# A change to a kernel

A Trainium2 kernel in raw Bass. Each change is traced through the code before it is run; then its result is given, and at the end why.

## The inputs

From the reference program:

~~~python
kernel_name = 'mk_hybrid_d1_jaxref_r8_01a65c'
~~~

The reference program's inputs, by name, type and shape:

~~~text
L0_attn_a_x: float32 [2, 2048, 128]
L0_attn_b_qkv_w: float32 [128, 384]
L0_attn_b_c1: float32 []
L0_attn_b_c2: float32 []
L0_attn_b_conv1_w: float32 [4, 1, 3]
L0_attn_b_gn_g: float32 [4]
L0_attn_b_gn_b: float32 [4]
L0_attn_b_conv2_w: float32 [1, 4, 3]
L0_attn_b_conv2_b: float32 [1]
L0_attn_b_ch_w1: float32 [128, 32]
L0_attn_b_ch_b1: float32 [32]
L0_attn_b_ch_w2: float32 [32, 128]
L0_attn_b_ch_b2: float32 [128]
L0_attn_b_proj_w: float32 [128, 128]
L0_attn_b_proj_b: float32 [128]
L0_ffn_wqkv: float32 [2, 128, 1536]
L0_ffn_q_scale: float32 [2, 64]
L0_ffn_k_scale: float32 [2, 64]
L0_ffn_wo: float32 [2, 512, 128]
L0_ffn_ln_g: float32 [2, 128]
L0_ffn_ln_b: float32 [2, 128]
L0_ffn_w1: float32 [2, 128, 682]
L0_ffn_b1: float32 [2, 682]
L0_ffn_w2: float32 [2, 341, 128]
L0_ffn_b2: float32 [2, 128]
~~~

## The kernel

This version passes the check below. Parts that the changes do not touch are left out, as marked.

~~~python
from collections import namedtuple
from contextlib import ExitStack
import numpy as np
import concourse.bass as bass
from concourse import mybir
F32 = mybir.dt.float32
BF16 = mybir.dt.bfloat16
F32R = mybir.dt.float32r
ALU = mybir.AluOpType
ACT = mybir.ActivationFunctionType
AX = mybir.AxisListType
NB, N, D = 2, 2048, 128
NT = N // 128
NH, DH, W = 8, 64, 64
HID = 341
CW = [114, 114, 113]
C0 = [0, 114, 228]
CH = 512
NCH = NB * N // CH
NTT = NB * NT
EPS = 1e-5
NEG = -1e30
RQ = 4
TS = 2 * NTT
NC = 2 * NCH
UNDER = 19104
def Names(**kw):
    return namedtuple("Names", list(kw))(**kw)
class Waiter:
    def __init__(self, e):
        self.e = e
        self.stood = {}
    def wait_ge(self, sem, value):
        if value > 0 and self.stood.get(id(sem), 0) < value:
            self.stood[id(sem)] = value
            self.e.wait_ge(sem, value)
def build(nc, a, out):
    ctx = ExitStack()
    with ctx:
        def sb(name, shape, dt=F32):
            return ctx.enter_context(nc.sbuf_tensor(name, shape, dt))
        sem_names = (
            "ld_cst ld_x0 ld_x1 ld_x2 ld_x3 ld_mk ld_small ld_ffw ld_attw ld_w2 s_out "
            "end_pe end_act end_dve end_pool "
            "in_tr in_x c_dve "
            "pl_hi pl_hi_dve pl_lo_dve pl_lo_pool ln_cen ln_sq ln_var ln_ln ln_rs ln_put ln_hi ln_lo "
            "sa_tr sa_tok sa_sc sa_ex sa_hi sa_lo sa_z sa_n sa_pv sa_out "
            "w_hi w_lo w_g w_2h w_2l w_c w_1h w_1l w_bm w_bb "
            "tb_ld tr_ld tr_sc tr_st ys_l sl_hi sl_lo ys_f sf_hi sf_lo "
            "la_pj la_sq la_ss la_rn la_qn la_ta la_tc la_rp la_hi la_hp la_lo la_ht la_lt la_mx la_mr "
            "la_v la_va la_own la_past la_s la_e la_d la_rc la_ot la_ox la_oe la_po la_out la_k0 "
            "ff_cen ff_sq ff_var ff_ln ff_rs ff_nf nh_hi nh_lo ff_g ff_ev ff_ge ff_l ff_hf ff_hi ff_lo ff_m2 ff_out "
            "res wv_w wv_p wv_c wv_sq wv_dd wv_mn wv_dm wv_rd wv_sum wv_ch wv_nb wv_gm wv_ga wv_cw wv_sg wv_ex wv_v wv_bc wv_bm "
            "wv_bs wv_z wv_o wv_x wv_nx wv_pw ou_tr ou_ca ou_cp").split()
        S = Names(**{n: ctx.enter_context(nc.semaphore(n)) for n in sem_names})
        yT = sb("yT", [128, NB, N])
        HH = sb("HH", [128, NB, N], F32R)
        HL = sb("HL", [128, NB, N], F32R)
        wqh = sb("wqh", [128, 2, 3 * NH * DH], F32R)
        wql = sb("wql", [128, 2, 3 * NH * DH], F32R)
        wo = sb("wo", [128, 2, 4, D])
        w1h = sb("w1h", [128, 2, 2 * HID], F32R)
        w1l = sb("w1l", [128, 2, 2 * HID], F32R)
        w2h = sb("w2h", [114, 2, 3, D], F32R)
        w2l = sb("w2l", [114, 2, 3, D], F32R)
        wb = sb("wb", [128, 3 * D])
        wp = sb("wp", [128, D])
        cw1 = sb("cw1", [128, 32])
        cw2 = sb("cw2", [32, D])
        cst = sb("cst", [128, 7, 128])
        cenr = sb("cenr", [128, 128], F32R)
        mk = sb("mk", [128, 2, 512], BF16)
        eye = sb("eye", [128, 512], BF16)
        idb = sb("idb", [128, 128], BF16)
        qks = sb("qks", [128, 2, 2, DH])
        b1c = sb("b1c", [114, 2, 6])
        b1r = sb("b1r", [114, 2, 6])
        vec = sb("vec", [128, 64])
        cstv = sb("cstv", [128, 8])
        ident, cen, avg, sdn, sup, edn, eup = (cst[:, i, :] for i in range(7))
        eps_ap = cstv[:, 0:1]
        turns = nc.dram_tensor("turns", (128, 2, 4 * DH * NT), F32, kind="Internal").ap()
        PS = ctx.enter_context(nc.psum_tensor("PS", [128, 8, 512], F32))
        counter = [0]
        def arena(scope, shape, dt=F32, parts=128):
            counter[0] += 1
            t = scope.enter_context(nc.sbuf_tensor(f"t{counter[0]}", [parts] + list(shape), dt))
            return t[tuple(slice(None) for _ in range(len(shape) + 1))]
        x_scope = ExitStack()
        with x_scope:
            x1 = x_scope.enter_context(nc.sbuf_tensor("x1", [128, NB, N], F32))
            with ExitStack() as sc:
                B0 = Names(xtok=arena(sc, [NB * NT, D]), mkf=arena(sc, [320]))
            with ExitStack() as sc:
                BN = Names(sq=[arena(sc, [CH]) for _ in range(3)], rs=[arena(sc, [CH]) for _ in range(3)])
            with ExitStack() as sc:
                BS = Names(ntok=arena(sc, [NT, 128]), nf=[arena(sc, [128]) for _ in range(3)],
                           nh=[arena(sc, [128], F32R) for _ in range(3)], nl=[arena(sc, [128], F32R) for _ in range(3)],
                           E=[arena(sc, [1024]) for _ in range(2)], Eh=[arena(sc, [N], F32R) for _ in range(3)],
                           El=[arena(sc, [N], F32R) for _ in range(3)], zz=arena(sc, [12]), stage=arena(sc, [1536]))
            with ExitStack() as sc:
                TT = NB * NT
                BW = Names(st=arena(sc, [5, NB * NT]), dd=[arena(sc, [4, 128]) for _ in range(3)],
                           d2=[arena(sc, [4, 128]) for _ in range(3)], dm=[arena(sc, [2, 128]) for _ in range(3)],
                           ysum=arena(sc, [NCH]), w=arena(sc, [16, NB * NT]),
                           h4=arena(sc, [4, NB * NT]), h5=arena(sc, [4, NB * NT]), h6=arena(sc, [4, NB * NT]),
                           h7=arena(sc, [4, NB * NT]), sm=arena(sc, [32]), wvT=arena(sc, [128]),
                           wpc=[arena(sc, [128]) for _ in range(2)], Mf=[arena(sc, [128]) for _ in range(2)],
                           Mh=[arena(sc, [128], F32R) for _ in range(2)], Ml=[arena(sc, [128], F32R) for _ in range(2)],
                           P=[arena(sc, [CH]) for _ in range(NCH)])
            with ExitStack() as sc:
                BO = Names(ob=[arena(sc, [4, 128]) for _ in range(8)])
            with ExitStack() as sc:
                BL = Names(sq=arena(sc, [NH * 2, DH]), qn=arena(sc, [NH * 2, DH]),
                           ta=[arena(sc, [NH * 2, DH]) for _ in range(2)], qh=arena(sc, [2 * NH * DH], BF16), ql=arena(sc, [2 * NH * DH], BF16),
                           tc=arena(sc, [NH * 2, DH]),
                           ss=arena(sc, [2, 32]), H=arena(sc, [2, 4, RQ * 128 + 64], BF16),
                           L=arena(sc, [2, 4, RQ * 128 + 64], BF16), mx=[arena(sc, [8], BF16) for _ in range(2)],
                           va=[arena(sc, [NH, DH + 1]) for _ in range(2)], vs=[arena(sc, [NH, DH + 1]) for _ in range(2)],
                           PT=[arena(sc, [2, 512]) for _ in range(2)], rc=[arena(sc, [2, 4, 1]) for _ in range(2)],
                           o=arena(sc, [2, 4, DH]), ot=arena(sc, [4, 128]),
                           tb=[arena(sc, [4 * DH]) for _ in range(4)], ysl=arena(sc, [CH]), ysf=arena(sc, [CH]),
                           hf=[arena(sc, [CH]) for _ in range(2)])
                rows4 = lambda ap: ap.rearrange("p a b c -> p (a b c)")
                BM = Names(sq=[BL.PT[0][:, 0, :], BL.PT[0][:, 1, :], BL.PT[1][:, 0, :]],
                           rs=[BL.PT[1][:, 1, :], rows4(BL.o), BL.ot.rearrange("p a b -> p (a b)")])
            with ExitStack() as over:
                over.enter_context(nc.sbuf_tensor("under", [128, UNDER], F32))
                with ExitStack() as sc:
                    BR = Names(w1=arena(sc, [2, 2 * HID]), w1g=arena(sc, [2, 2 * HID]),
                               tb=[arena(sc, [4 * DH]) for _ in range(2)])
                with ExitStack() as sc:
                    BV = Names(wce=arena(sc, [258]), wceh=arena(sc, [258], F32R), wcel=arena(sc, [258], F32R))
                with ExitStack() as sc:
# ... lines 135 to 139 left out
        bc = lambda ap, n: ap.rearrange("(o n) -> o n", o=1).to_broadcast([128, n])
# ... lines 141 to 168 left out
        def halves(e, o, ah, al, bh, bl, more=False, stop=True):
            e.matmul(o, ah, bh, start=not more, stop=False, skip_group_check=True)
            e.matmul(o, ah, bl, start=False, stop=False, skip_group_check=True)
            return e.matmul(o, al, bh, start=False, stop=stop, skip_group_check=True)
        def load_sp(e):
# ... lines 174 to 178 left out
            for i, n in enumerate(("L0_ffn_q_scale", "L0_ffn_k_scale")):
                e.e.dma_start(qks[:, :, i, :],
                              a[n].rearrange("(o l) d -> o l d", o=1).to_broadcast([128, 2, DH])).then_inc(S.ld_small, 16)
# ... lines 182 to 185 left out
        def load_pe(e):
            def turn(part):
                for g in part:
                    e.wait_ge((S.ld_x0, S.ld_x1, S.ld_x2, S.ld_x3)[g // 2], 16)
                    e.wait_ge(S.in_x, g - 2 + 1)
                    for j in range(4):
                        mm = e.e.transpose(PS[:, g % 2, j * 128:(j + 1) * 128], B0.xtok[:, 4 * g + j, :], ident)
                    mm.then_inc(S.in_tr, 1)
# ... lines 194 to 196 left out
            turn(range(4))
            e.wait_ge(S.c_dve, 2)
            norm(range(1))
            turn(range(4, 6))
            norm(range(1, 2))
            turn(range(6, 8))
# ... lines 203 to 225 left out
        def load_dve(e):
            e.wait_ge(S.ld_cst, 16)
            e.e.tensor_copy(idb[:, :], ident)
# ... lines 229 to 231 left out
            def masks():
                for x in range(2):
                    e.e.tensor_copy(mk[:, x, :].rearrange("p (c k) -> p c k", k=128),
                                    B0.mkf[:, 128 * x:128 * x + 128].rearrange("p (o k) -> p o k", o=1).to_broadcast([128, 4, 128]))
                e.e.tensor_copy(eye[:, :].rearrange("p (c k) -> p c k", k=64),
                                B0.mkf[:, 256:320].rearrange("p (o k) -> p o k", o=1).to_broadcast([128, 8, 64]))
# ... lines 238 to 375 left out
        def self_attention_pe(e, stage):
            others_ended(e, stage)
            def rows(b):
                for g in range(4):
                    e.wait_ge(S.sa_out, 4 * b)
                    for j in range(4):
                        t = 4 * g + j
                        mm = e.e.transpose(PS[:, 4 + g, j * 128:(j + 1) * 128], yT[:, b, t * 128:(t + 1) * 128], ident)
                    mm.then_inc(S.sa_tr, 1)
            for b in range(NB):
                for m in range(NT + 2):
                    if m == 1:
                        rows(b)
                    for h in range(2):
                        if m < NT:
# ... lines 391 to 393 left out
                            for j in range(2):
                                ms = slice(m * 128, (m + 1) * 128)
                                ns = slice((2 * h + j) * 512, (2 * h + j + 1) * 512)
                                mm = halves(e.e, PS[:, 2 * h + j, :], HH[:, b, ms], HL[:, b, ms], HH[:, b, ns], HL[:, b, ns])
                            mm.then_inc(S.sa_sc, 1)
                        if m >= 2:
# ... lines 400 to 405 left out
                            for j in (2 * h, 2 * h + 1):
# ... lines 407 to 410 left out
                                mm = e.e.matmul(o, BS.nl[k], BS.Eh[k][:, js], start=False, stop=(q == NT - 1))
                            if h == 1:
                                mm.then_inc(S.sa_pv, 1)
# ... lines 414 to 478 left out
        def self_attention_pool(e, stage):
            others_ended(e, stage)
            def scale_turns(l):
                for p in range(NT * l, NT * l + NT):
                    tb = BR.tb[p % 2].rearrange("p (c x) -> p c x", c=2)
                    e.wait_ge(S.tr_ld, 16 * (p + 1))
                    e.e.tensor_tensor(tb, tb, qks[:, l, :, :].rearrange("p a b -> p (a b)")[:, None, :]
                                      .to_broadcast([128, 2, 2 * DH]), ALU.mult).then_inc(S.tr_sc, 1)
# ... lines 487 to 493 left out
            for l in range(2):
                e.e.tensor_tensor(BR.w1g[:, l, :], BR.w1[:, l, :], vec[:, l:l + 1].to_broadcast([128, 2 * HID]),
# ... lines 496 to 541 left out
        def layers_sp(e, stage, u, k):
# ... lines 543 to 559 left out
            def shift_half(p):
# ... lines 561 to 563 left out
                e.wait_ge(S.la_out, hi(TS - 4 + 2 * h + 1) + 1)
                e.e.dma_start(BL.ysl[0:64, cols(p)], yT[0:64, 1, n0:n0 + CH // 2]).then_inc(S.ys_f, 16)
                e.e.dma_start(BL.ysl[64:128, cols(p)], yT[64:128, 1, n0 - 1:n0 + CH // 2 - 1]).then_inc(S.ys_f, 16)
            def shift_for_feed_forward(C):
                e.wait_ge(S.ff_nf, NP * u + C)
                e.wait_ge(S.la_out, hi(4 * C + 3) + 1)
# ... lines 570 to 576 left out
            def own(i):
                e.wait_ge(S.la_va, hi(i) + 1)
                if i >= 2:
                    e.wait_ge(S.la_d, hi(i - 2) + 1)
                e.wait_ge(S.la_own, 16 * hi(i))
                e.e.dma_start(BL.vs[i % 2][64:128, :, :], BL.va[i % 2][0:64, :, :]).then_inc(S.la_own, 16)
            def past(i):
                if i >= 1:
                    e.wait_ge(S.la_d, hi(i - 1) + 1)
                if i < TS - 1:
                    e.wait_ge(S.la_past, 16 * (hi(i) - u))
                    e.e.dma_start(BL.vs[(i + 1) % 2][0:64, :, :], BL.va[i % 2][64:128, :, :]).then_inc(S.la_past, 16)
            def turn(i, part, to, ready, sem):
                c0 = (i % RQ) * 128
                e.wait_ge(ready, hi(i) + 1)
                if i >= RQ - 1:
                    e.wait_ge(S.la_s, hi(i - RQ + 1) + 1)
# ... lines 594 to 601 left out
            for s in range(STEPS):
                if s + 2 < TS:
                    tables(s + 2)
                if 0 <= s - 2 < TS:
                    turn(s - 2, BL.qh, BL.H, S.la_hi, S.la_ht)
                    turn(s - 2, BL.ql, BL.L, S.la_lo, S.la_lt)
# ... lines 608 to 622 left out
                e.wait_ge(S.ou_ca, 5)
                e.e.dma_start(od[:, 28:30, :], BO.ob[7][:, 0:2, :]).then_inc(S.s_out, 16)
                e.wait_ge(S.ou_cp, 4)
                e.e.dma_start(od[:, 30:32, :], BO.ob[7][:, 2:4, :]).then_inc(S.s_out, 16)
                e.wait_ge(S.s_out, 9 * 16)
        def layers_pe(e, stage, u, k):
            others_ended(e, stage)
            def norm(part):
                layernorm_pe(e, k, BM, lambda c: split_ready(e, c, k), part, BESIDE)
            norm(range(7))
            hi = lambda i: TS * u + i
            rows = (slice(0, 64), slice(64, 128))
            def first_weights():
                e.wait_ge(S.ln_put, NCH * k + NCH)
                e.wait_ge(S.w_g, 2)
                e.wait_ge(S.ld_small, 16 * (len(small) + 2))
                for l in range(2):
                    for x in range(2):
                        e.e.matmul(PS[:, 4 + 2 * l + x, 0:HID], cen, BR.w1g[:, l, HID * x:HID * x + HID], start=True,
                                   stop=True).then_inc(S.w_c, 1)
                for l in range(2):
                    for i in range(6):
                        s0, wd = HID * (i // 3) + C0[i % 3], CW[i % 3]
                        mm = e.e.matmul(PS[0:wd, 3, 6 * l + i:6 * l + i + 1], BR.w1[:, l, s0:s0 + wd],
                                        vec[:, 2 + l:3 + l], start=True, stop=True)
                mm.then_inc(S.w_bm, 1)
            def project(i):
                l = tile(i)[0]
                ts = slice((i % 4) * 128, (i % 4) * 128 + 128)
                h, hl = attended(HH, i // 4)[:, ts], attended(HL, i // 4)[:, ts]
                e.wait_ge(S.sl_lo, NC * u + i // 4 + 1)
                e.wait_ge(S.la_qn, hi(i))
                for x in range(2):
                    xs = slice(x * 512, (x + 1) * 512)
                    mm = halves(e.e, PS[:, x, :], h, hl, wqh[:, l, xs], wql[:, l, xs])
                mm.then_inc(S.la_pj, 1)
            def values(i):
                l = tile(i)[0]
                ts = slice((i % 4) * 128, (i % 4) * 128 + 128)
                h, hl = attended(HH, i // 4)[:, ts], attended(HL, i // 4)[:, ts]
                e.wait_ge(S.ln_put, NCH * k + NCH)
                e.wait_ge(S.la_e, hi(i))
                e.wait_ge(S.w_1l, 4)
                halves(e.e, PS[:, 4, :], h, hl, wqh[:, l, 1024:1536], wql[:, l, 1024:1536]).then_inc(S.la_v, 1)
            def maxima(i):
                c0 = (i % RQ) * 128
                e.wait_ge(S.la_ht, turned(u, i + 1))
                e.wait_ge(S.la_lo, hi(i) + 1)
                e.wait_ge(S.la_k0, u + 1)
                e.wait_ge(S.w_bb, 1)
                for w in range(2):
                    for s in range(2):
                        e.e.matmul(PS[rows[w], 2 + s, :], eye[rows[s], 0:64], mk[rows[s], 0 if i % NT or w else 1, :],
                                   start=True, stop=False, skip_group_check=True)
                for c in range(4):
                    for w in range(2):
                        for s in range(2):
                            mm = e.e.matmul(PS[rows[w], 2 + s, 128 * c:128 * c + 128],
                                            BL.H[rows[s], 0, c, 64 + c0 + 64 * w:128 + c0 + 64 * w],
                                            BL.H[rows[s], 1, c, c0 + 64 * w:c0 + 64 * w + 128], start=False, stop=True,
                                            skip_group_check=True)
                mm.then_inc(S.la_mx, 1)
            def scores(i):
                c0 = (i % RQ) * 128
                e.wait_ge(S.la_va, hi(i) + 1)
                e.wait_ge(S.la_out, hi(i - 1))
                e.wait_ge(S.la_lt, turned(u, i + 1))
                windows = lambda ap, w: ap.rearrange("p (c w q) -> p c w q", w=2, q=64)[:, :, w, :]
                for s in range(2):
                    if i % NT:
                        e.e.matmul(PS[:, 4 + s, :], mk[rows[s], 0, 0:128], eye[rows[s], :], start=True, stop=False,
                                   skip_group_check=True)
                    else:
                        for w in range(2):
                            e.e.matmul(windows(PS[:, 4 + s, :], w), mk[rows[s], 1 - w, 0:128], windows(eye[rows[s], :], w),
                                       start=w == 0, stop=False, skip_group_check=True)
                for c in range(4):
                    for w in range(2):
                        qs, ks = slice(64 + c0 + 64 * w, 128 + c0 + 64 * w), slice(c0 + 64 * w, c0 + 64 * w + 128)
                        for kx, qx in ((BL.H, BL.H), (BL.H, BL.L), (BL.L, BL.H)):
# ... lines 703 to 716 stand in the diff
                fed_banks_free(i + 3)
                e.wait_ge(S.la_e, hi(i) + 1)
                e.wait_ge(S.la_own, 16 * (hi(i) + 1))
                if i >= 1:
                    e.wait_ge(S.la_past, 16 * (hi(i) - u))
                for h in range(NH):
                    for w in range(2):
                        V = (BL.vs if w == 0 else BL.va)[i % 2]
                        qs = slice(128 * (h // 2) + 64 * w, 128 * (h // 2) + 64 * w + 64)
                        mm = e.e.matmul(PS[rows[w], 6 + h // 4, 65 * (h % 4):65 * (h % 4) + 65], BL.PT[i % 2][:, h % 2, qs],
                                        V[:, h, :], start=True, stop=True, skip_group_check=True)
                mm.then_inc(S.la_d, 1)
            def turn_result(i):
                e.wait_ge(S.la_ot, hi(i) + 1)
                o = BL.o.rearrange("p b h d -> p (b h d)")
                for j in range(4):
                    mm = e.e.transpose(PS[:, 7, j * 128:(j + 1) * 128], o[:, j * 128:(j + 1) * 128], ident)
                mm.then_inc(S.la_ox, 1)
            def project_out(i):
                l = tile(i)[0]
                e.wait_ge(S.la_oe, hi(i) + 1)
                e.wait_ge(S.la_e, hi(min(i + 1, TS - 1)) + 1)
                e.wait_ge(S.la_out, hi(i))
                if chunk_at(i + 4, 9) is not None:
                    e.wait_ge(S.ff_sq, NP * u + chunk_at(i + 4, 9) + 1)
                for j in range(4):
                    mm = e.e.matmul(PS[:, 5, 0:128], wo[:, l, j, :], BL.ot[:, j, :], start=(j == 0), stop=(j == 3))
                mm.then_inc(S.la_po, 1)
            def fed_banks_free(s):
                if chunk_at(s, 11) is not None:
                    e.wait_ge(S.ff_ev, evicted(u, chunk_at(s, 11), 1))
                if chunk_at(s, 12) is not None:
                    e.wait_ge(S.ff_ev, evicted(u, chunk_at(s, 12), 2))
                if chunk_at(s, 16) is not None:
                    e.wait_ge(S.ff_out, NP * u + chunk_at(s, 16) + 1)
                if chunk_at(s, 13) is not None:
                    e.wait_ge(S.ff_hf, 3 * (NP * u + chunk_at(s, 13)) + 2)
                if chunk_at(s, 14) is not None:
                    e.wait_ge(S.ff_hf, 3 * (NP * u + chunk_at(s, 14)) + 3)
                if chunk_at(s, 10) is not None:
                    e.wait_ge(S.ff_nf, NP * u + chunk_at(s, 10) + 1)
            def first(C, i, x, bank, sem):
                l, c1 = layer_of(C), HID * x + C0[i]
                e.wait_ge(S.nh_lo, NP * u + C + 1)
                e.wait_ge(S.w_1h, 4)
                e.wait_ge(S.w_1l, 4)
                cs = slice(c1, c1 + CW[i])
                halves(e.e, PS[0:CW[i], bank, wide(C)], w1h[:, l, cs], w1l[:, l, cs], fed(HH, C), fed(HL, C)).then_inc(sem, 1)
            def centred(C, bank):
                e.wait_ge(S.sf_lo, NP * u + C + 1)
                e.wait_ge(S.la_e, hi(min(4 * C + 6, TS - 1)) + 1)
                e.wait_ge(S.la_out, hi(min(4 * C + 5, TS - 1)) if bank == 5 else 0)
                e.e.matmul(PS[:, bank, wide(C)], cenr[:, :], fed(HH, C), start=True, stop=False)
                e.e.matmul(PS[:, bank, wide(C)], cenr[:, :], fed(HL, C), start=False, stop=True).then_inc(S.ff_cen, 1)
            def variance(C, bank):
                e.wait_ge(S.ff_sq, NP * u + C + 1)
                e.e.matmul(PS[:, bank, wide(C)], avg, BF.sq[:, cols(C)], start=True, stop=True).then_inc(S.ff_var, 1)
            def second(C, bank):
                l = layer_of(C)
                e.wait_ge(S.w_2l, 2)
                for i in range(3):
                    e.wait_ge(S.ff_lo, 3 * (NP * u + C) + i + 1)
                    wd = slice(0, CW[i])
                    mm = halves(e.e, PS[:, bank, wide(C)], w2h[wd, l, i, :], w2l[wd, l, i, :], hidden(HH, C, i), hidden(HL, C, i),
                                more=i > 0, stop=i == 2)
                mm.then_inc(S.ff_m2, 1)
            def feed_bank_6(s):
                if s >= 4:
                    e.wait_ge(S.la_ot, hi(min(s - 4, TS - 1)) + 1)
                if chunk_at(s, 11) is not None:
                    first(chunk_at(s, 11), 0, 1, 6, S.ff_g)
                if chunk_at(s, 12) is not None:
                    first(chunk_at(s, 12), 2, 1, 6, S.ff_g)
                if chunk_at(s, 13) is not None:
                    first(chunk_at(s, 13), 0, 0, 6, S.ff_l)
                if chunk_at(s, 10) is not None:
                    variance(chunk_at(s, 10), 6)
            def feed_bank_7(s):
                if chunk_at(s, 9) is not None:
                    centred(chunk_at(s, 9), 5)
                if s == STEPS - 1:
                    centred(NC - 1, 4)
                if s >= 4:
                    e.wait_ge(S.la_oe, hi(min(s - 4, TS - 1)) + 1)
                if chunk_at(s, 11) is not None:
                    first(chunk_at(s, 11), 1, 1, 7, S.ff_g)
                if chunk_at(s, 16) is not None:
                    second(chunk_at(s, 16), 7)
                if chunk_at(s, 13) is not None:
                    first(chunk_at(s, 13), 1, 0, 7, S.ff_l)
                if chunk_at(s, 14) is not None:
                    first(chunk_at(s, 14), 2, 0, 7, S.ff_l)
            def result(g, bank, tiles=range(4)):
                for j in tiles:
                    mm = e.e.transpose(PS[:, bank, j * 128:(j + 1) * 128], chunk(x1, g)[:, j * 128:(j + 1) * 128], ident)
                mm.then_inc(S.ou_tr, 1)
            for s in range(STEPS):
# ... lines 814 to 822 stand in the diff
                if s == 0:
                    norm(range(7, NCH + 2))
                if on(2):
                    values(s - 2)
                feed_bank_7(s)
                if u == 0 and s == 1:
                    first_weights()
                late = chunk_at(s, 9) is not None
                if on(4) and not late:
                    project_out(s - 4)
                if on(2):
                    maxima(s - 2)
                if on(4) and late:
                    project_out(s - 4)
                if on(3):
                    gather(s - 3)
                if s == STEPS - 2 and u == 1:
                    e.wait_ge(S.la_mr, hi(TS - 1) + 1)
                    for g in range(4):
                        result(g, (2, 3, 0, 1)[g])
                if s == STEPS - 1:
                    if u == 1:
                        e.wait_ge(S.ou_cp, 2)
                    variance(NC - 1, 1)
            A, B, Z0, Z1 = NC - 3, NC - 2, NC - 1, NC
            last = hi(TS - 1) + 1
            e.wait_ge(S.la_oe, last)
            e.wait_ge(S.la_ot, last)
            e.wait_ge(S.ff_ev, evicted(u, B, 1))
            second(A, 7)
            first(B, 2, 1, 6, S.ff_g)
            if u == 1:
                e.wait_ge(S.ou_cp, 1)
            first(B, 0, 0, 3, S.ff_l)
            if u == 1:
                e.wait_ge(S.ou_ca, 2)
            first(B, 1, 0, 2, S.ff_l)
            e.wait_ge(S.la_out, last)
            centred(Z1, 5)
            e.wait_ge(S.la_qn, last)
            first(B, 2, 0, 0, S.ff_l)
            e.wait_ge(S.ff_out, NP * u + A + 1)
            variance(Z1, 7)
            if u == 1:
                result(4, 4)
            e.wait_ge(S.ff_nf, NP * u + Z0 + 1)
            first(Z0, 0, 1, 1, S.ff_g)
            e.wait_ge(S.ff_ge, 3 * (NP * u + B) + 3)
            first(Z0, 1, 1, 6, S.ff_g)
            e.wait_ge(S.ff_hf, 3 * (NP * u + B) + 1)
            first(Z0, 2, 1, 3, S.ff_g)
            e.wait_ge(S.ff_hf, 3 * (NP * u + B) + 2)
            first(Z0, 0, 0, 2, S.ff_l)
            e.wait_ge(S.ff_hf, 3 * (NP * u + B) + 3)
            first(Z0, 1, 0, 0, S.ff_l)
            first(Z0, 2, 0, 5, S.ff_l)
            for i, bank in enumerate((1, 6, 3)):
                e.wait_ge(S.ff_ge, 3 * (NP * u + Z0) + i + 1)
                first(Z1, i, 1, bank, S.ff_g)
            for i, bank in enumerate((2, 0, 5)):
                e.wait_ge(S.ff_hf, 3 * (NP * u + Z0) + i + 1)
                first(Z1, i, 0, bank, S.ff_l)
            if u == 1:
                e.wait_ge(S.ou_cp, 3)
            second(B, 4)
            e.wait_ge(S.ff_nf, NP * u + Z1 + 1)
            second(Z0, 7)
            if u == 1:
                result(5, 1)
                e.wait_ge(S.ff_out, NP * u + B + 1)
                result(6, 4)
            e.wait_ge(S.ff_ge, 3 * (NP * u + Z1) + 2)
            second(Z1, 6)
            if u == 0:
                pe_end(e)
            else:
                e.wait_ge(S.ff_out, NP * u + Z0 + 1)
                result(7, 3, range(2))
                e.wait_ge(S.ff_out, NP * u + Z1 + 1)
                result(7, 0, range(2, 4))
        def layers_act(e, stage, u, k):
# ... lines 904 to 932 left out
            def copy_values(i):
                e.wait_ge(S.la_v, hi(i) + 1)
                if i >= 2:
                    e.wait_ge(S.la_d, hi(i - 2) + 1)
                    e.wait_ge(S.la_own, 16 * (hi(i - 2) + 1))
                    e.wait_ge(S.la_past, 16 * (hi(i - 2) + 1 - u))
                e.e.copy(BL.va[i % 2][:, :, 0:DH], PS[:, 4, :].rearrange("p (h d) -> p h d", d=DH)).then_inc(S.la_va, 1)
            def exps(i):
                e.wait_ge(S.la_s, hi(i) + 1)
                if i >= 2:
                    e.wait_ge(S.la_d, hi(i - 2) + 1)
                e.e.activation(BL.PT[i % 2], PS[:, 4:6, :], ACT.Exp).then_inc(S.la_e, 1)
            def copy_result(i):
                e.wait_ge(S.la_ox, hi(i) + 1)
                e.wait_ge(S.la_po, hi(i))
                e.e.copy(BL.ot.rearrange("p c q -> p (c q)"), PS[:, 7, :]).then_inc(S.la_oe, 1)
            def high_for_attention(C):
                G = NC * u + C
                e.wait_ge(S.ys_l, ys_count(G + 1))
                if C >= 2:
                    e.wait_ge(S.la_v, hi(4 * C - 5) + 1)
                e.e.copy(attended(HH, C), BL.ysl).then_inc(S.sl_hi, 1)
            def high_for_feed_forward(C):
                G = NP * u + C
                e.wait_ge(S.ys_f, fed_shifts(u, C))
                if C >= NC - 1:
                    e.wait_ge(S.la_v, hi(TS - 1) + 1)
                elif C >= 2:
# ... lines 961 to 1009 left out
            for s in range(STEPS):
                on = lambda lag: 0 <= s - lag < TS
# ... lines 1012 to 1014 left out
                if on(2):
                    high(s - 2)
                if after_gelus and on(4):
                    copy_result(s - 4)
                if on(2):
                    high_there(s - 2)
                if on(3):
                    exps(s - 3)
                if on(4) and not after_gelus:
# ... lines 1024 to 1030 left out
                if on(0):
# ... lines 1032 to 1040 left out
                if on(2):
# ... lines 1042 to 1048 left out
                if on(0):
# ... lines 1050 to 1092 left out
        def layers_dve(e, stage, u, k):
# ... lines 1094 to 1114 left out
            def normed(i):
# ... lines 1116 to 1118 left out
                e.e.scalar_tensor_tensor(BL.qn, ss[:, 16:32].rearrange("p (a o) -> p a o", o=1)
                                         .to_broadcast([128, 2 * NH, DH]), 1e12,
                                         PS[:, 0:2, :].rearrange("p x (h d) -> p (x h) d", d=DH), ALU.min,
                                         ALU.mult).then_inc(S.la_qn, 1)
            def rope(i):
# ... lines 1124 to 1127 left out
                e.e.tensor_tensor(BL.ta[i % 2].rearrange("p (x h) d -> p x h d", x=2),
                                  BL.qn.rearrange("p (x h) d -> p x h d", x=2), cos.to_broadcast([128, 2, NH, DH]),
                                  ALU.mult).then_inc(S.la_ta, 1)
            def low(i):
# ... lines 1132 to 1135 left out
                if i % NT == NT - 1:
                    e.wait_ge(S.la_s, hi(i - RQ + 1) + 1)
# ... lines 1138 to 1140 left out
            def reduce_maxima(i):
                e.wait_ge(S.la_mx, hi(i) + 1)
                if i >= 2:
                    e.wait_ge(S.la_s, hi(i - 2) + 1)
                e.e.tensor_reduce(BL.mx[i % 2], PS[:, 2:4, :].rearrange("p s (c k) -> p (s c) k", k=128), AX.X, ALU.max,
                                  negate=True).then_inc(S.la_mr, 1)
            def divide(i):
                sums = PS[:, 6:8, 0:4 * (DH + 1)].rearrange("p b (h d) -> p b h d", d=DH + 1)
                rc = BL.rc[i % 2]
                e.wait_ge(S.la_d, hi(i) + 1)
                e.e.reciprocal(rc, sums[:, :, :, DH:DH + 1]).then_inc(S.la_rc, 1)
                e.wait_ge(S.la_rc, hi(i) + 1)
                e.wait_ge(S.la_ox, hi(i))
                e.e.tensor_tensor(BL.o, sums[:, :, :, 0:DH], rc.to_broadcast([128, 2, 4, DH]), ALU.mult).then_inc(S.la_ot, 1)
            def add_out(i):
                _, b, t = tile(i)
                dst = yT[:, b, t * 128:(t + 1) * 128]
                e.wait_ge(S.la_po, hi(i) + 1)
                e.e.tensor_tensor(dst, PS[:, 5, 0:128], dst, ALU.add).then_inc(S.la_out, 1)
# ... lines 1160 to 1164 left out
            def gated(C, i, bank):
# ... lines 1166 to 1171 left out
                else:
                    e.wait_ge(S.la_ox, hi(TS - 1) + 1)
# ... lines 1174 to 1193 left out
            e.e.memset(BL.H[:, 1, :, 0:64], 0.0).then_inc(S.la_k0, 1)
# ... lines 1195 to 1197 left out
            for s in range(STEPS):
                on = lambda lag: 0 <= s - lag < TS
                if on(4):
                    divide(s - 4)
                if on(1):
# ... lines 1203 to 1206 left out
                if on(2):
# ... lines 1208 to 1210 left out
                if on(0):
# ... lines 1212 to 1222 left out
                if on(4):
# ... lines 1224 to 1226 left out
                if on(2):
# ... lines 1228 to 1269 left out
        def layers_pool(e, stage, u, k):
# ... lines 1271 to 1273 left out
            def rope(i):
# ... lines 1275 to 1279 left out
                e.e.tensor_tensor(BL.tc.rearrange("p (x h) d -> p x h d", x=2), BL.qn.rearrange("p (x h) d -> p x h d", x=2),
                                  sin.to_broadcast([128, 2, NH, DH]), ALU.mult).then_inc(S.la_tc, 1)
# ... lines 1282 to 1300 left out
            def add_residual(C):
                c = C - NCH
                e.wait_ge(S.la_out, hi(4 * C + 3) + 1)
# ... lines 1304 to 1329 left out
        def value_weights_dve(e):
# ... lines 1331 to 1337 left out
            e.e.tensor_tensor(BV.wce[:, 0:256].rearrange("p (a b) -> p a b", b=128), wb2,
                              wm.rearrange("p (a o) -> p a o", o=1).to_broadcast([128, 2, 128]),
# ... lines 1340 to 1355 left out
        def weighted_values_pe(e, stage):
# ... lines 1357 to 1360 left out
            def statistics(j):
# ... lines 1362 to 1366 left out
                elif j:
                    e.wait_ge(S.ln_put, 2 * NCH + 4 + 2 * j)
                for s in range(2):
                    h, hl = tokens(HH, 2 * j + s), tokens(HL, 2 * j + s)
                    mm = halves(e.e, PS[:, 2 * (j % 3) + s, 0:258], h, hl, BV.wceh, BV.wcel)
                mm.then_inc(S.wv_p, 1)
            def neighbours(src, nch):
                view = lambda ap: ap.rearrange("p (c b t) -> p c b t", b=NB, t=NT)
                s = view(src)
                for d, (m, ed) in enumerate(((sdn, edn), (sup, eup))):
                    o = PS[:, 3 + d, 0:nch * TT]
                    ov = view(o)
                    e.e.matmul(o, m, src, start=True, stop=False, skip_group_check=True)
                    do = ov[:, :, :, 1:NT] if d == 0 else ov[:, :, :, 0:NT - 1]
                    di = s[:, :, :, 0:NT - 1] if d == 0 else s[:, :, :, 1:NT]
                    mm = e.e.matmul(do, ed, di, start=False, stop=True, skip_group_check=True)
                mm.then_inc(S.wv_nb, 1)
# ... lines 1384 to 1390 left out
            e.e.transpose(PS[:, 0, 0:128], wb[:, 256:384], ident).then_inc(S.wv_v, 1)
# ... lines 1392 to 1398 left out
            e.e.matmul(PS[:, 6, 8:10], cw2[:, :], sm[0:32, 10:12], start=True, stop=True,
                       skip_group_check=True).then_inc(S.wv_cw, 1)
            e.wait_ge(S.wv_ch, WVC["mean1"])
            e.e.matmul(PS[:, 5, 8:16], avg, sm[:, 0:8], start=True, stop=True, skip_group_check=True).then_inc(S.wv_gm, 1)
# ... lines 1403 to 1415 left out
            for c in range(NCH):
# ... lines 1417 to 1421 left out
                for j in range(4):
                    t = 4 * c + j
                    mm = e.e.matmul(PS[:, c, 128 * j:128 * j + 128], BW.w[:, 5, t:t + 1].to_broadcast([128, 128]), ident,
                                    start=True, stop=True, skip_group_check=True)
                mm.then_inc(S.wv_bs, 1)
# ... lines 1427 to 1476 left out
        def weighted_values_pool(e, stage):
# ... lines 1478 to 1484 left out
            for c in range(NCH):
                e.e.tensor_tensor(chunk(x1, c), chunk(x1, c), vec[:, 6:7].to_broadcast([128, CH]), ALU.add).then_inc(S.wv_nx, 1)
# ... lines 1487 to 1495 left out
        def weighted_values_dve(e, stage):
# ... lines 1497 to 1536 left out
            over = lambda ap: ap.rearrange("p (o t) -> p o t", o=1).to_broadcast([128, 4, TT])
            tap = lambda c0, k: vec[:, c0:c0 + 12].rearrange("p (c k) -> p c k", k=3)[:, :, k:k + 1].to_broadcast([128, 4, TT])
            of_c = lambda c0: vec[:, c0:c0 + 4].rearrange("p (c o) -> p c o", o=1)
            cb = lambda ap: ap.rearrange("p c (b t) -> p (c b) t", b=NB)
            eight = lambda ap: ap.rearrange("p (x o) -> p x o", o=1).to_broadcast([128, 8, NT])
# ... lines 1542 to 1566 left out
            follow(v.tensor_tensor(sm[:, 24:32].rearrange("p (c b) -> p c b", b=NB),
                                   sm[:, 24:32].rearrange("p (c b) -> p c b", b=NB),
                                   of_c(24).to_broadcast([128, 4, NB]), ALU.mult))
            follow(v.tensor_tensor(cb(h4), cb(h4), eight(sm[:, 24:32]), ALU.mult))
            follow(v.tensor_tensor(h4, h4, of_c(28).to_broadcast([128, 4, TT]), ALU.add))
# ... lines 1572 to 1653 left out
    S = np.stack([sgn(8 * s * sc), sgn(s / sc)], 1)
# ... lines 1655 to 1658 left out
    I = np.eye(128, dtype=f)
# ... lines 1660 to 1692 left out
~~~

## The check

Each version is built for the chip and then run in the instruction-level simulator with its race detector on. The run must end, and the outputs must be finite and agree with the reference within bounds. A version can fail by a data race, a semaphore race, a deadlock, NaN or inf, wrong values, a read of memory that it has not written, or a refusal by the build. The simulator fills memory that was never written with NaN and refuses most reads of bytes that still belong to an earlier tile. The race detector takes semaphore waits and drains, with what follows from them, as order. Queue order serves between TensorE's matmuls and transposes, except in the row-tile case below; on another engine it does not order a compute instruction's write after an earlier compute instruction's read, whatever the distance. It also counts as data races, when nothing orders them, two engines on one PSUM bank and 32-partition quadrant, reads included; two matmuls from different row tiles of one tiling mode into one bank and quadrant; and two Pool instructions in which different Q7 cores both read or both write the same 16 partitions, the cores being counted from each operand's start partition. A wait on an engine's compute instruction covers its earlier compute instructions. Most reads of SBUF or PSUM bytes last written under another tensor's name are refused, padding included.

## Change 1, to the kernel above

~~~diff
--- before.py
+++ after.py
@@ -703,14 +703,16 @@
                             for s in range(2):
                                 e.e.matmul(PS[:, 4 + s, 128 * c + 64 * w:128 * c + 64 * w + 64], kx[rows[s], 1, c, ks],
                                            qx[rows[s], 0, c, qs], start=False, stop=False, skip_group_check=True)
-            def take_off_maxima(i):
+            def take_off_maxima(i, turn):
                 e.wait_ge(S.la_mr, hi(i) + 1)
-                for s in range(2):
-                    for c in range(4):
-                        mm = e.e.matmul(PS[:, 4 + s, 128 * c:128 * c + 128],
-                                        BL.mx[i % 2][:, 4 * s + c:4 * s + c + 1].to_broadcast([128, 128]), idb[:, :],
-                                        start=False, stop=True, skip_group_check=True)
-                mm.then_inc(S.la_s, 1)
+                for c in range(4):
+                    for w in range(2):
+                        s, q0 = (w + turn) % 2, 128 * c + 64 * w
+                        mm = e.e.matmul(PS[:, 4 + s, q0:q0 + 64],
+                                        BL.mx[i % 2][rows[w], 4 * s + c:4 * s + c + 1].to_broadcast([64, 128]),
+                                        idb[rows[w], 64 * w:64 * w + 64], start=False, stop=True, skip_group_check=True)
+                if turn == 1:
+                    mm.then_inc(S.la_s, 1)
             def gather(i):
                 e.wait_ge(S.la_ot, hi(i))
                 e.wait_ge(S.la_oe, hi(i))
@@ -814,9 +816,13 @@
                 on = lambda lag: 0 <= s - lag < TS
                 if on(3):
                     scores(s - 3)
-                    take_off_maxima(s - 3)
+                    take_off_maxima(s - 3, 0)
                 if on(4):
                     turn_result(s - 4)
+                elif on(3):
+                    e.e.transpose(PS[:, 7, 0:128], ident, ident)
+                if on(3):
+                    take_off_maxima(s - 3, 1)
                 feed_bank_6(s)
                 if on(0):
                     project(s)
~~~

### Trace

**Step 1. The hunks.**
- Hunk 1 gives `take_off_maxima` a `turn` argument. Eight K=128, N=128 matmuls become two calls of eight K=64, N=64 matmuls on banks 4 and 5. They read `BL.mx[i % 2]` and `idb`. `la_s` is incremented only when `turn == 1`.
- Hunk 2 puts `turn_result(s - 4)` (bank 7) between the two calls. Where only `on(3)` holds, a transpose of `ident` into `PS[:, 7, 0:128]` stands there instead.

**Step 2. Arithmetic and coverage.** The old product gave out[m, n] = mx[n] over 128 columns. The new one sums over k in `rows[w]` of mx[k] times `idb[rows[w], 64 * w:64 * w + 64]`, which is the diagonal block of the identity, so column n receives mx[64w + n].
- It lands at `q0 = 128 * c + 64 * w`, so the query index within the 128-block is the same as before.
- `maxima` writes `PS[rows[w], 2 + s, ...]` for window w, so partition 64w + q of `mx` holds query q of window w, and column 4s + c is (s, c).
- Turn 0 gives (w, s) = (0,0), (1,1). Turn 1 gives (0,1), (1,0). With c from 0 to 3 that is sixteen blocks of 64 columns, which is two banks of 512, each column once.

No value is lost or doubled.

**Step 3. Operand legality.** The stationary operand is `[64, 128]` bf16, broadcast from `[64, 1]`. The moving operand is `[64, 64]` bf16 and the output is `[128, 64]` fp32. Start partitions are 0 and 64. `scores` already issues this shape: `mk[rows[s], 0, 0:128]` has K=64, M=128. The transpose at s = 3 takes fp32 `ident` to fp32 PSUM, like the other transposes here. `idb` is written in `load_dve` as all 128 rows, so its two sub-blocks are covered.

**Step 4. Accumulation bits.** In `scores`, the first matmul into each of banks 4 and 5 has `start=True`, and the mask matmuls cover all 512 columns (for i % NT == 0 through the two windows, the second with `start=w == 0` false). The new matmuls have `start=False`, so they add. The Trainium skill's PSUM page says `first_mm` clears bits bank-wide; none is issued to 4 or 5 between the turns, because the transposes target bank 7. `stop=True` is harmless with `skip_group_check=True`, and the skill states `last_mm` has no effect.

**Step 5. Row tiles in turn 0.** Is a bank reached from two row tiles? `scores` uses `rows[s]` into bank 4 + s, so bank 4 is row tile 0 and bank 5 is row tile 1. Turn 0 has s = w, so `rows[0]` goes to bank 4 and `rows[1]` to bank 5. Each bank keeps its own row tile from the mask through turn 0, and queue order serves within a row tile.

**Step 6. Row tiles across the turns.** Turn 1 sends `rows[0]` to bank 5 and `rows[1]` to bank 4, all four quadrants. Bank 4 was last written by row tile 0 in turn 0 (c = 3, w = 0), bank 5 by row tile 1 (c = 3, w = 1). These are different row tiles of one tiling mode in one bank, the forbidden pair unless ordered. What stands between?
- s = 3: `on(4)` is false and `on(3)` true, so the `elif` issues one K=128 transpose.
- s = 4, a middle step, and s = TS + 2: `on(4)` holds, so `turn_result` issues four K=128 transposes.
- s = TS + 3: no `take_off_maxima`.

So every pass has a full-row instruction in between. It is in another tiling mode and uses both row tiles' rows, so queue order applies from each turn-0 matmul to it, and from it to each turn-1 matmul. The check excepts only pairs across row tiles of one mode. Both pairs then follow transitively: tile 0, full array, tile 1. The skill also says MATMULs start and complete in program order. Some doubt remains over how the detector credits an intervening full-array instruction without a semaphore.

**Step 7. After turn 1.** The last matmul is c = 3, w = 1, s = 0 on bank 4 from row tile 1, and it carries the increment. Does `la_s` cover row tile 0's bank 5 writes? A wait on an engine's compute instruction covers its earlier compute instructions, and the skill's TensorE page calls a single increment on the last tile sound. `exps` waits `la_s` at hi(i)+1 before reading banks 4 and 5. The next writer, `values(s - 2)`, waits `la_e` for tile s - 3, and the next `scores` waits `la_va`, so no row-tile pair crosses steps unordered.

**Step 8. Lifetime of `mx`.** Turn 1 reads `BL.mx[i % 2]` later than before. Its overwriter, `reduce_maxima(i + 2)`, waits `la_s` at hi(i)+1, which is now raised after turn 1. The repeated `la_mr` wait is already satisfied.

**Step 9. Can the later `la_s` close a cycle?** `turn_result(s - 4)` waits `la_ot`, so la_s(s-3) now depends on `divide(s - 4)`. That waits `la_d` for s - 4, raised by PE `gather` in step s - 1, and `la_ox` of the previous tile. `divide` stands first in DVE step s. Earlier DVE work at step s - 1 asks `reduce_maxima(s - 3)` for la_s(s-5) and `low(s - 3)` at most for la_s(s-6). `exps(s - 3)` needs la_s(s-3), but neither `divide(s - 4)` nor its inputs need that exp. `copy_result(s - 4)` may precede `exps` in ACT when `after_gelus`; it waits `la_ox`, which PE raises before turn 1 without needing ACT work of step s, and `la_po` of tile s - 5 from PE step s - 1. No printed cycle; some DVE and ACT lines are left out.

**Step 10. Bank 7 at s = 3.** Who could still read it?
- u = 0: `first_weights` writes banks 4 to 7 at s = 1. PE's `values(0)` at s = 2 waits `w_1l` 4, the low halves of all four, before the transpose; the consumers themselves are left out.
- Layernorm banks: the same call waits `ln_put` at NCH·k + NCH.
- u = 1: `others_ended` opens the stage; its body is left out.
- `feed_bank_7` starts at lags of 9 and more, apparently too late for s = 3 (`chunk_at` is left out).

Afterwards `gather(0)` writes bank 7 from the same queue with `start=True`, so the identity left there is overwritten before `divide` reads its columns.

**Step 11. Weighing.** Arithmetic, shapes, bits and semaphore counts hold. The riskiest access is turn 1's `rows[1]` write to bank 4 after turn 0's `rows[0]` write; `turn_result(s - 4)`, or at s = 3 `e.e.transpose(PS[:, 7, 0:128], ident, ident)`, closes it. The forecast is a pass, with a bank conflict between row tiles as the main alternative should the detector not credit the full-array transposes.

Verdict before the run: it passes the check (chance of passing: 77 in 100).

### Result

The version failed with a data race.

~~~text
PsumBankConflict: PSUM bank conflict (core 0): PE WRITE(PS) and the earlier PE WRITE(PS) both use PSUM bank 5, partitions 0-31, and nothing orders them: the earlier instruction is PE instruction #997 and engine PE is only synchronized with PE instructions through #937. PSUM collision: two Tensor Engine matmuls from different row tiles (stationary operands at SBUF partitions 64 and 0, tiling mode 64x128) write the same PSUM bank quadrant (partitions 0-127 and 0-127) without ordering. The PE array runs different row tiles of one tiling mode concurrently; on trn2 this is NRT error 1004 (PSUM_COLLISION) at 4 or more fp32 columns per matmul and silently wrong sums at 1-2 columns.
Prior Instruction I-3955 :  PE Matmult out=[dt.float32@PS_set+3008:[[4096, 128], [1, 64]]] in=[dt.bfloat16@idb_set+8256:[[128, 64], [1, 64]], dt.bfloat16@t81_set+519:[[8, 64], [0, 128]]] start_tensor_calc=False stop_tensor_calc=True tile_size=(64, 128) tile_position=(64, 0) 
Current Instruction I-3957 :  PE Matmult out=[dt.float32@PS_set+2560:[[4096, 128], [1, 64]]] in=[dt.bfloat16@idb_set:[[128, 64], [1, 64]], dt.bfloat16@t81_set+4:[[8, 64], [0, 128]]] start_tensor_calc=False stop_tensor_calc=True tile_size=(64, 128) tile_position=(0, 0) 
~~~

## Trying a fix

Step 6 names this pair but wrongly lets a full-array transpose order it. The prior write, at 3008 = 2560 + 448, is turn 0's c = 3, w = 1, s = 1 from row tile 64. The current one, at 2560 with `mx` column 4, is turn 1's c = 0, w = 0, s = 1 from row tile 0. One instruction number lies between them, so this is s = 3, with its single transpose of `ident`. PE is synchronized only through #937, short of #997. The index `(w + turn) % 2` set this off; bank 4 has the mirrored pair, and the four transposes of `turn_result` supply no wait either. Both windows' maxima belong in both banks, so with the K=64 split the crossing must stay: PE can wait for turn 0's completion before turn 1.

~~~diff
--- before.py
+++ after.py
@@ -48,5 +48,5 @@
             "w_hi w_lo w_g w_2h w_2l w_c w_1h w_1l w_bm w_bb "
             "tb_ld tr_ld tr_sc tr_st ys_l sl_hi sl_lo ys_f sf_hi sf_lo "
-            "la_pj la_sq la_ss la_rn la_qn la_ta la_tc la_rp la_hi la_hp la_lo la_ht la_lt la_mx la_mr "
+            "la_pj la_sq la_ss la_rn la_qn la_ta la_tc la_rp la_hi la_hp la_lo la_ht la_lt la_mx la_mr la_t0 "
             "la_v la_va la_own la_past la_s la_e la_d la_rc la_ot la_ox la_oe la_po la_out la_k0 "
             "ff_cen ff_sq ff_var ff_ln ff_rs ff_nf nh_hi nh_lo ff_g ff_ev ff_ge ff_l ff_hf ff_hi ff_lo ff_m2 ff_out "
@@ -706,4 +706,6 @@
             def take_off_maxima(i, turn):
                 e.wait_ge(S.la_mr, hi(i) + 1)
+                if turn == 1:
+                    e.wait_ge(S.la_t0, hi(i) + 1)
                 for c in range(4):
                     for w in range(2):
@@ -712,6 +714,5 @@
                                         BL.mx[i % 2][rows[w], 4 * s + c:4 * s + c + 1].to_broadcast([64, 128]),
                                         idb[rows[w], 64 * w:64 * w + 64], start=False, stop=True, skip_group_check=True)
-                if turn == 1:
-                    mm.then_inc(S.la_s, 1)
+                mm.then_inc(S.la_s if turn == 1 else S.la_t0, 1)
             def gather(i):
                 e.wait_ge(S.la_ot, hi(i))
~~~

Turn 0's last matmul raises the new semaphore `la_t0`, and PE waits for it before turn 1. That wait covers turn 0's earlier writes and those of `scores`, so banks 4 and 5 are both ordered. The count rises once per tile, as `hi(i) + 1` expects over both values of u, and the next increment follows the wait on PE. One more semaphore should fit. The main remaining risk is bank 7 at s = 3 for u = 1. Chance of passing: 88 in 100.

The patched version passed the check.

The run confirms that the wait on `la_t0` orders the two turns in every step where both run, and that no further fault stood behind it. It cures the fault under the check's rule; the patched version was not run on a chip. The transpose of `ident` at s = 3 stays, though the order that the check credits never rested on it.

## Why change 1 failed

The check's rule decides: TensorE queue order does not serve across row tiles of one tiling mode that write one bank and quadrant, and a transpose into another bank is neither a wait nor a drain. The Trainium skill's PSUM page makes software synchronise row tiles that share a bank. Whether a full-array transpose in between would prevent the overlap on a chip was not run. Before the change, the maxima were taken off in full-array mode, so no such pair arose; the crossing that the fix keeps is forced only by the K=64 split.

The trace in hindsight. Step 6 found the pair, then closed it: "Both pairs then follow transitively: tile 0, full array, tile 1". The full-row instruction is there in every pass, but the check draws no order from it. It assumed that queue order composes from row tile to full array to the other row tile. It also cited in-order start and completion, which holds but does not exclude the overlap of row tiles that the Trainium skill's TensorE page shows.

The question to ask was which PE wait covers turn 0's matmuls before turn 1. In the failing version the printed code has none: `la_s` is raised only when `turn == 1`, `la_mr` was already met, and `la_ot` in `turn_result` concerns tile s - 4. Steps with `turn_result` therefore hold the same unordered pair; the failing run stopped before showing one.

Step 6 admitted doubt, and the forecast went against it. Step 11 repeats the error where it says that `turn_result(s - 4)`, or the transpose at s = 3, closes the conflict. Step 7 stands: the next `scores` follows `values`, which waits `la_e` beyond turn 1.

To carry over. Where an edit makes two row tiles of one tiling mode write one PSUM bank and quadrant, look for a semaphore wait or a drain that orders the first tile's matmuls before the second's. The semaphore may be raised by those matmuls or by a later TensorE compute instruction, and the order may also follow through another engine. A full-array instruction on another bank between them, by itself, gives the checker no order.
